# A change to a kernel

A Trainium2 kernel in raw Bass. Each change is traced through the code before it is run; then its result is given, and at the end why.

## The inputs

From the reference program:

~~~python
kernel_name = 'mk_seq_postln_d1_jaxref_r4_5e6651'
_drawn_inputs = setup_inputs
def setup_inputs(seed: int=0):
    np.random.seed(seed)
    _w = jnp.asarray
    def _L0_attn_setup():
        import math
        import jax, jax.numpy as jnp
        import numpy as np
        B, S, DIM, HEADS = (1, 512, 256, 16)
        HEAD_DIM = DIM // HEADS
        key = jax.random.key(seed)
        ks = jax.random.split(key, 6)
        scale = DIM ** (-0.5)
        x = jax.random.normal(ks[0], (B, S, DIM), jnp.float32)
        wq = jax.random.normal(ks[1], (DIM, DIM), jnp.float32) * scale
        wk = jax.random.normal(ks[2], (DIM, DIM), jnp.float32) * scale
        wv = jax.random.normal(ks[3], (DIM, DIM), jnp.float32) * scale
        wo = jax.random.normal(ks[4], (DIM, DIM), jnp.float32) * scale
        pope_bias = -jax.random.uniform(ks[5], (HEADS, HEAD_DIM), jnp.float32) * 3.0
        return {'x': x, 'wq': wq, 'wk': wk, 'wv': wv, 'wo': wo, 'pope_bias': pope_bias}
    _L0_attn_in = _L0_attn_setup()
    def _L0_ffn_setup():
        import math
        import jax, jax.numpy as jnp
        import numpy as np
        D_MODEL = 256
        D_HIDDEN = 1024
        N_EXPERTS = 8
        TOP_K = 2
        CAPACITY_FACTOR = 1.25
        key = jax.random.key(seed)
        ks = jax.random.split(key, 8)
        s = 0.02
        x = jax.random.normal(ks[0], (4, 512, D_MODEL), dtype=jnp.float32)
        router_w = jax.random.normal(ks[1], (D_MODEL, N_EXPERTS), dtype=jnp.float32) * s
        router_b = jnp.zeros((N_EXPERTS,), dtype=jnp.float32)
        w1 = jax.random.normal(ks[2], (N_EXPERTS, D_MODEL, D_HIDDEN), dtype=jnp.float32) * s
        b1 = jnp.zeros((N_EXPERTS, D_HIDDEN), dtype=jnp.float32)
        w2 = jax.random.normal(ks[3], (N_EXPERTS, D_HIDDEN, D_MODEL), dtype=jnp.float32) * s
        b2 = jnp.zeros((N_EXPERTS, D_MODEL), dtype=jnp.float32)
        return {'x': x, 'router_w': router_w, 'router_b': router_b, 'w1': w1, 'b1': b1, 'w2': w2, 'b2': b2}
    _L0_ffn_in = _L0_ffn_setup()
    _d = {'L0_attn_x': _L0_attn_in['x'], 'L0_attn_wq': _L0_attn_in['wq'], 'L0_attn_wk': _L0_attn_in['wk'], 'L0_attn_wv': _L0_attn_in['wv'], 'L0_attn_wo': _L0_attn_in['wo'], 'L0_attn_pope_bias': _L0_attn_in['pope_bias'], 'L0_ffn_router_w': _L0_ffn_in['router_w'], 'L0_ffn_router_b': _L0_ffn_in['router_b'], 'L0_ffn_w1': _L0_ffn_in['w1'], 'L0_ffn_b1': _L0_ffn_in['b1'], 'L0_ffn_w2': _L0_ffn_in['w2'], 'L0_ffn_b2': _L0_ffn_in['b2']}
    _x0 = _d['L0_attn_x']
    _d['L0_attn_x'] = jax.random.normal(jax.random.fold_in(jax.random.key(seed), 1), (4, 1024, 256), dtype=_x0.dtype)
    del _x0
    return _d
def setup_inputs(seed=0):
    import zlib
    import numpy as np
    out = dict(_drawn_inputs(seed))
    spreads = {'L0_ffn_router_b': (0.0, 0.473), 'L0_ffn_b1': (0.0, 0.8), 'L0_ffn_b2': (0.0, 0.4)}
    factors = {}
    for name, (base, spread) in spreads.items():
        noise = np.random.default_rng([zlib.crc32(name.encode()), seed]).standard_normal(out[name].shape)
        drawn = base * np.exp(spread * noise) if base else spread * noise
        out[name] = jnp.asarray(drawn.astype(out[name].dtype))
    for name, factor in factors.items():
        out[name] = (out[name] * factor).astype(out[name].dtype)
    return out
~~~

## The kernel

This version passes the check below. Parts that the changes do not touch are left out, as marked.

~~~python
from contextlib import ExitStack
import concourse.bass as bass
from concourse import mybir
F32 = mybir.dt.float32
F32R = mybir.dt.float32r
BF16 = mybir.dt.bfloat16
I32 = mybir.dt.int32
ALU = mybir.AluOpType
ACT = mybir.ActivationFunctionType
AX = mybir.AxisListType
P = 128
BATCH, SEQ, DIM, HEADS = 4, 1024, 256, 16
HD = DIM // HEADS
EXPERTS, HIDDEN = 8, 1024
TOKENS = BATCH * SEQ
CAP = -(-TOKENS * 5 // (EXPERTS * 4))
SLOTS = EXPERTS * CAP
EPS = 1e-5
PI = 3.1415927410125732
KC = DIM // P
TB = SEQ // P
GH = 4
GROUPS = HEADS // GH
HALF = SEQ // 2
STEPS = 2 * TB
NG = BATCH * GROUPS
NSTEP = NG * STEPS
ROWS = 3 * 2 * HD
BOUND = 60.0
# ... lines 30 to 35 stand in the diff
    def put(s, job):
        at.setdefault(s, []).append(job)
# ... lines 38 to 42 left out
    for grp in range(0, NG - 2, 2):
# ... lines 44 to 59 left out
TAIL = {
    False: dict(project=(8, 9, 11, 12), rstd=14, norm=15, turn=(19, 21, 23, 26), router=(20, 22, 25, 28),
                exp=29, top=30, place=31),
    True: dict(project=(4, 5, 6, 7), rstd=8, norm=9, turn=(10, 12, 14, 16), router=(11, 13, 15, 17),
# ... lines 64 to 70 stand in the diff
    for s in range(first, last + 1):
        for job in jobs.get(s, ()):
# ... lines 73 to 98 stand in the diff
        br = sb("br", [P, EXPERTS])
        tri_f = sb("tri_f", [P, P])
# ... lines 101 to 103 left out
        blocks = sb("blocks", [P, P], BF16)
        square = sb("square", [P, HALF], BF16)
# ... lines 106 to 123 stand in the diff
        prob = [sb(f"prob{i}", [P, 2 * HALF]) for i in range(NPB)]
        oraw = sb("oraw", [P, HALF])
# ... lines 126 to 132 stand in the diff
        x1T = sb("x1T", [P, 2, KC, P])
        rt = sb("rt", [P, 12, TB, EXPERTS])
        rs = sb("rs", [P, 16, TB])
        mask = sb("mask", [P, TB, EXPERTS], BF16)
        before = sb("before", [P, EXPERTS], BF16)
# ... lines 138 to 141 left out
        spsum = [ctx.enter_context(nc.psum_tensor(f"spsum{i}", [P, 2, HALF], F32)) for i in range(NSB)]
        opsum = ctx.enter_context(nc.psum_tensor("opsum", [P, HALF], F32))
        misc = ctx.enter_context(nc.psum_tensor("misc", [P, HALF], F32))
        s_wqk, s_trig, s_wv = sem("s_wqk"), sem("s_trig"), sem("s_wv")
# ... lines 146 to 152 stand in the diff
        s_full, s_free = sem("s_misc_full"), sem("s_misc_free")
        s_abs, s_soft = sem("s_abs"), sem("s_soft")
        s_split = sem("s_split")
        s_store = [sem(f"s_store{i}") for i in range(4)]
        s_square, s_over, s_flag = sem("s_square"), sem("s_over"), sem("s_flag")
        s_fill = [sem(f"s_fill{i}") for i in range(2)]
        s_score, s_exp, s_pv = sem("s_score"), sem("s_exp"), sem("s_pv")
        s_ofree, s_norm, s_aT = sem("s_ofree"), sem("s_onorm"), sem("s_aT")
        s_var, s_rstd, s_x1 = sem("s_var"), sem("s_rstd"), sem("s_x1")
        s_logit, s_gexp, s_mask, s_idx = sem("s_logit"), sem("s_gexp"), sem("s_mask"), sem("s_idx")
# ... lines 163 to 169 stand in the diff
        def tail_at(s, what):
            for b in range(BATCH):
                if s == STEPS * GROUPS * (b + 1) + TAIL[b == BATCH - 1][what]:
                    return b
            return None
# ... lines 175 to 184 stand in the diff
            sp.dma_start(br[:], br_d.to_broadcast((P, EXPERTS))).then_inc(s_const, 16)
            sp.dma_start(ident[:], ident_d).then_inc(s_const, 16)
# ... lines 187 to 194 stand in the diff
                    sp.wait_ge(s_store[i], 32 * (grp // 2 + 1))
                if grp >= 2:
                    sp.wait_ge(s_score, 2 * STEPS * (grp - 1))
                for qk, stack, terms in ((0, qst, (0, 0, 1)), (1, kst, (0, 1, 0))):
                    for r, part in enumerate(terms):
                        sp.dma_start(stack[par][2 * HD * r:2 * HD * (r + 1)].bitcast(F32),
# ... lines 201 to 207 stand in the diff
                    sp.wait_ge(g_free, (GEN + 2) * (grp + 1))
                    sp.wait_ge(s_fill[par], 112 * (grp // 2 + 1))
# ... lines 210 to 213 left out
            def gather_heads(blk):
                b, g, qh = blk // (2 * GROUPS), blk // 2 % GROUPS, blk % 2
                sp.wait_ge(s_norm, blk + 1)
                if b and blk % (2 * GROUPS) == 0:
                    sp.wait_ge(s_full, number["project", b - 1, 3] + 1)
                for j in range(GH):
# ... lines 220 to 226 stand in the diff
                b = grp // GROUPS
                if grp:
                    gather_heads(2 * grp - 1)
                if 1 <= grp < NG - 1:
# ... lines 231 to 249 stand in the diff
                u = 4 * c + i
                pool.wait_ge(s_raw, u + 1)
                if u:
                    pool.wait_ge(s_full, number["norms", (u - 1) // 4, (u - 1) % 4] + 1)
                pool.tensor_tensor(square[:], raw[:], raw[:], ALU.mult).then_inc(s_square, 1)
# ... lines 255 to 258 left out
                for part in range(2):
                    pool.dma_start(
                        split_d[qk, b, part, 8 * ct:8 * ct + 8, :, HALF * half:HALF * (half + 1)]
                        .rearrange("h (d t) n -> (h d) t n", t=2),
# ... lines 263 to 272 stand in the diff
                            disp_d, bass.IndirectOffsetOnAxis(ap=scatter_idx[:, k, t:t + 1], axis=0),
                            res[:, t, :], None, bounds_check=SLOTS - 1,
                            oob_is_err=False).then_inc(s_scat, 16)
            def normalise(blk):
                pool.wait_ge(s_sums, blk + 1)
# ... lines 278 to 289 stand in the diff
                    if job[0] == "place":
                        scatter(job[1])
            pool.wait_ge(s_scat, 16 * 2 * TB * BATCH)
            pool.wait_ge(s_x1d, 16 * BATCH)
        @block.scalar
        def _(act):
            done = [0]
# ... lines 297 to 303 left out
            def softplus(u):
                act.wait_ge(s_abs, u + 1)
                chained(act.activation(soft[:], soft[:], ACT.Exp))
                act.activation(soft[:], soft[:], ACT.Ln, bias=1.0).then_inc(s_soft, 1)
            def rstd_guess(b):
# ... lines 309 to 314 stand in the diff
            for s in range(first, last + 1):
                if 0 <= s < NSTEP:
                    for u in (2 * s, 2 * s + 1):
                        act.wait_ge(s_score, u + 1)
                        if u >= NPB:
                            act.wait_ge(s_pv, (u - NPB) // 2 + 1)
                        act.activation(prob[u % NPB][:], spsum[u % NSB][:].rearrange("p a n -> p (a n)"),
                                       ACT.Exp, scale=HD ** -0.5).then_inc(s_exp, 1)
# ... lines 323 to 328 stand in the diff
                    gates_exp(b)
        @block.tensor
        def _(pe):
# ... lines 332 to 334 left out
            def run(job):
                kind, c, i = (*job, 0)[:3]
                begin(job)
                if kind == "qk":
                    ct, qk, half = c % KC, i % 2, i // 2
# ... lines 340 to 451 left out
        def _(dve):
            links = [0]
            def link(ins):
                links[0] += 1
                ins.then_inc(s_chain, 1)
                dve.wait_ge(s_chain, links[0])
            counts = {}
            def tell(ins, s):
                counts[s.name] = counts.get(s.name, 0) + 1
                ins.then_inc(s, 1)
                dve.wait_ge(s, counts[s.name])
            link(dve.memset(ones_col[:], 1.0))
# ... lines 464 to 470 stand in the diff
            link(dve.scalar_tensor_tensor(ang[:, 2, :], ang[:, 1, :], -1.0, ang[:, 1, :], ALU.mult, ALU.min))
# ... lines 472 to 491 left out
            def split_unit(c, i):
                ct, qk, half = c % KC, i % 2, i // 2
# ... lines 494 to 500 stand in the diff
                                       table[:, :, HALF * half:HALF * (half + 1)], ALU.mult))
                if u >= 2:
                    v = u - 2
                    dve.wait_ge(s_store[v % 4], 32 * (v // 4 + 1))
                tell(dve.tensor_copy(split[u % 2][:, 0], emb[:]), s_hi)
            def read_out(job):
# ... lines 507 to 516 left out
                elif kind == "norms":
                    qk, half = i % 2, i // 2
# ... lines 519 to 529 left out
                    tell_flag()
# ... lines 531 to 541 stand in the diff
                elif kind == "turn":
# ... lines 543 to 560 left out
            def norm(b):
# ... lines 562 to 568 stand in the diff
                tell(ins, s_x1)
            def top_two(b):
                dve.wait_ge(s_gexp, b + 1)
# ... lines 572 to 577 stand in the diff
                    link(dve.tensor_tensor(rt[:, 7], g, wide(rs[:, 3 + k, :]), ALU.is_equal))
# ... lines 579 to 587 left out
            def slots(b):
# ... lines 589 to 593 left out
                for k in range(2):
                    link(dve.tensor_tensor(rt[:, 10], rt[:, 4 + k], rt[:, 8], ALU.mult))
# ... lines 596 to 604 stand in the diff
                        if b:
                            dve.wait_ge(s_scat, 16 * 2 * TB * b)
                    ins = dve.tensor_tensor(scatter_idx[:, k, :], rs[:, 8, :], rs[:, 9, :], ALU.add)
# ... lines 608 to 654 left out
def newton(dve, link, lnt):
    link(dve.tensor_tensor(lnt[:, 3, :], lnt[:, 2, :], lnt[:, 2, :], ALU.mult))
# ... lines 657 to 799 stand in the diff
            def link(ins):
# ... lines 801 to 850 stand in the diff
def kernel(L0_attn_x, L0_attn_wq, L0_attn_wk, L0_attn_wv, L0_attn_wo, L0_attn_pope_bias,
# ... lines 852 to 864 left out
    arrays = {
# ... lines 866 to 878 left out
        "trig": np.ascontiguousarray(np.tile(trig, (P // HD, 1, 1))),
        "ident": np.eye(P, dtype=np.float32),
        "tri": np.triu(np.ones((P, P), np.float32)),
# ... lines 882 to 887 stand in the diff
            for n, a in arrays.items()]
# ... lines 889 to 892 left out
~~~

## The check

Each version is built for the chip and then run in the instruction-level simulator with its race detector on. The run must end, and the outputs must be finite and agree with the reference within bounds. A version can fail by a data race, a semaphore race, a deadlock, NaN or inf, wrong values, a read of memory that it has not written, or a refusal by the build. The simulator fills memory that was never written with NaN and refuses most reads of bytes that still belong to an earlier tile. The race detector takes semaphore waits and drains, with what follows from them, as order. Queue order serves between TensorE's matmuls and transposes, except in the row-tile case below; on another engine it does not order a compute instruction's write after an earlier compute instruction's read, whatever the distance. It also counts as data races, when nothing orders them, two engines on one PSUM bank and 32-partition quadrant, reads included; two matmuls from different row tiles of one tiling mode into one bank and quadrant; and two Pool instructions in which different Q7 cores both read or both write the same 16 partitions, the cores being counted from each operand's start partition. A wait on an engine's compute instruction covers its earlier compute instructions. Most reads of SBUF or PSUM bytes last written under another tensor's name are refused, padding included.

## Change 1, to the kernel above

~~~diff
--- before.py
+++ after.py
@@ -30,6 +30,9 @@
 ST = CAP // P
 HK = HIDDEN // P
 CH = CAP // 2
+GATES = DIM
+TOKEN = DIM + EXPERTS
+WIDE = TOKEN + 1
 OOB = 2 * SLOTS
 def misc_schedule():
     at = {}
@@ -64,7 +67,7 @@
                exp=18, top=19, place=20),
 }
 def build(nc, x_d, xT_d, wq_d, wk_d, wv_d, wo_d, bias_d, wr_d, br_d, w1_d, b1_d, w2_d, b2_d,
-          trig_d, ident_d, tri_d, blocks_d, rev_d, base_d, out):
+          trig_d, ident_d, tri_d, blocks_d, rev_d, base_d, blank_d, number_d, tile_d, out):
     jobs = misc_schedule()
     first, last = min(jobs), NSTEP + TAIL[True]["place"] + 1
     number, n = {}, 0
@@ -73,26 +76,36 @@
             number[job] = n
             n += 1
     split_d = nc.dram_tensor("split_scratch", (2, BATCH, 2, HEADS, 2 * HD, SEQ), F32).ap()
-    disp_d = nc.dram_tensor("dispatched", (SLOTS, DIM), F32).ap()
-    x1_d = nc.dram_tensor("x1_scratch", (TOKENS, DIM), F32).ap()
-    eo_d = nc.dram_tensor("expert_out", (SLOTS, DIM), F32).ap()
+    disp_d = nc.dram_tensor("dispatched", (SLOTS, WIDE), F32).ap()
+    sum_d = nc.dram_tensor("sum_scratch", (TOKENS + CAP, DIM), F32).ap()
     with ExitStack() as both:
         sb2 = lambda name, shape, dt=F32: both.enter_context(nc.sbuf_tensor(name, shape, dt))
         ident = sb2("ident", [P, P])
-        gather_idx = sb2("gather_idx", [P, BATCH * TB, 2], I32)
-        gate_w = sb2("gate_w", [P, BATCH * TB, 2])
+        area_k = sb2("area_k", [P, KC * 2 * SEQ])
+        area_q = sb2("area_q", [P, GH, SEQ], F32R)
+        area_s = sb2("area_s", [P, 2 * 2 * 2 * HALF], F32R)
+        areas = (area_k, area_q, area_s)
         attention(nc, jobs, number, first, last, x_d, xT_d, wq_d, wk_d, wv_d, wo_d, bias_d, wr_d,
-                  br_d, trig_d, ident_d, tri_d, blocks_d, rev_d, base_d, split_d, disp_d,
-                  x1_d, ident, gather_idx, gate_w)
-        experts(nc, w1_d, b1_d, w2_d, b2_d, disp_d, x1_d, eo_d, ident, gather_idx, gate_w, out)
+                  br_d, trig_d, ident_d, tri_d, blocks_d, rev_d, base_d, blank_d, number_d, w1_d,
+                  w2_d, split_d, disp_d, sum_d, ident, areas)
+        experts(nc, w1_d, b1_d, w2_d, b2_d, tile_d, disp_d, sum_d, ident, areas, out)
+def weight_views(areas):
+    area_k, area_q, area_s = areas
+    raw1 = area_k[:, 0:KC * HIDDEN].rearrange("p (k n) -> p k n", k=KC)
+    raw2 = area_k[:, KC * HIDDEN:].rearrange("p (k n) -> p k n", k=HK)
+    w1s = area_s[:].rearrange("p (s k n) -> p s k n", s=2, k=KC)
+    w2s = area_q[:].rearrange("p (s a) n -> p s (a n)", s=2).rearrange("p s (k n) -> p s k n", k=HK)
+    return raw1, raw2, w1s, w2s
 def attention(nc, jobs, number, first, last, x_d, xT_d, wq_d, wk_d, wv_d, wo_d, bias_d, wr_d, br_d,
-              trig_d, ident_d, tri_d, blocks_d, rev_d, base_d, split_d, disp_d, x1_d,
-              ident, gather_idx, gate_w):
+              trig_d, ident_d, tri_d, blocks_d, rev_d, base_d, blank_d, number_d, w1_d, w2_d,
+              split_d, disp_d, sum_d, ident, areas):
     with ExitStack() as ctx:
         sb = lambda name, shape, dt=F32: ctx.enter_context(nc.sbuf_tensor(name, shape, dt))
         sem = lambda name: ctx.enter_context(nc.semaphore(name))
-        qtrig = sb("qtrig", [P, 2, SEQ])
-        ktrig = sb("ktrig", [P, KC, 2, SEQ])
+        area_k, area_q, area_s = areas
+        qtrig = sb("qtrig", [P, 2, SEQ])[:]
+        ktrig = area_k[:].rearrange("p (k t n) -> p k t n", k=KC, t=2)
+        raw1, raw2, w1s, w2s = weight_views(areas)
         wqkv = sb("wqkv", [P, 3, KC, DIM])
         woT = sb("woT", [P, KC, DIM])
         wr = sb("wr", [P, KC, EXPERTS])
@@ -106,18 +119,20 @@
         ones_col = sb("ones_col", [P, 1])
         rev = sb("rev", [P, TB, EXPERTS])
         slot_base = sb("slot_base", [P, TB, EXPERTS])
-        zeros = sb("zeros", [P, DIM])
+        blank = sb("blank", [P, WIDE])
+        token_no = sb("token_no", [P, BATCH * TB])
         ang = sb("ang", [P, 6, KC])
-        xT = sb("xT", [P, KC, SEQ])
+        xT = sb("xT", [P, KC, SEQ])[:]
         raw = sb("raw", [P, HALF])
         soft = sb("soft", [P, HALF])
         emb = sb("emb", [P, 2, HALF])
-        split = [sb(f"split{i}", [P, 2, 2, HALF], F32R) for i in range(2)]
+        split = [area_s[:, 4 * HALF * i:4 * HALF * (i + 1)].rearrange("p (s t n) -> p s t n", s=2, t=2)
+                 for i in range(2)]
         tops = sb("tops", [P, 4])
         top2 = sb("top2", [P, 3])
         over = sb("over", [P, 1])
         flags = sb("flags", [1, NG // 2], I32)
-        qst = [sb(f"qst{i}", [ROWS + 1, GH, SEQ], F32R) for i in range(2)]
+        qst = [area_q[0:ROWS + 1], sb("qst1", [ROWS + 1, GH, SEQ], F32R)[:]]
         kst = [sb(f"kst{i}", [ROWS + 1, GH, SEQ], F32R) for i in range(2)]
         val = [sb(f"val{i}", [P, TB, HEADS, HD + 1]) for i in range(2)]
         NPB, NSB = 4, 3
@@ -126,7 +141,7 @@
         oden = sb("oden", [P, HALF])
         onorm = sb("onorm", [P, HALF])
         aT = sb("aT", [P, KC, SEQ])
-        res = sb("res", [P, TB, DIM])
+        res = sb("res", [P, TB, WIDE])
         stats = sb("stats", [P, TB, 6])
         mv = sb("mv", [P, TB, 2])
         lnt = sb("lnt", [P, 5, TB])
@@ -146,7 +161,7 @@
         s_setup, s_sums = sem("s_setup"), sem("s_sums")
         s_raw, s_hi = sem("s_raw"), sem("s_hi")
         s_const, s_xT, s_res, s_zero = sem("s_const"), sem("s_xT"), sem("s_res"), sem("s_zero")
-        s_init = sem("s_init")
+        s_blank, s_w0, s_whi = sem("s_blank"), sem("s_w0"), sem("s_whi")
         s_chain = sem("s_chain")
         s_actchain = sem("s_actchain")
         s_angle, s_sin = sem("s_angle"), sem("s_sin")
@@ -163,7 +178,7 @@
         s_scat, s_x1d = sem("s_scat"), sem("s_x1d")
         g_full, g_free, g_row = sem("s_gen_full"), sem("s_gen_free"), sem("s_gen_row")
         GEN = 2 * GH * TB
-        NCONST = 8
+        NCONST = 9
         block = ctx.enter_context(nc.Block())
         def jobs_at(s):
             return jobs.get(s, ())
@@ -175,10 +190,11 @@
         @block.sync
         def _(sp):
             sp.dma_start(wqkv[:, 0], wq_d).then_inc(s_wqk, 16)
-            sp.dma_start(xT[:], xT_d[0]).then_inc(s_xT, 16)
+            sp.dma_start(xT, xT_d[0]).then_inc(s_xT, 16)
             sp.dma_start(wqkv[:, 1], wk_d).then_inc(s_wqk, 16)
             sp.dma_start(ang[:, 0, :], bias_d).then_inc(s_trig, 16)
-            sp.dma_start(qtrig[:], trig_d).then_inc(s_trig, 16)
+            sp.dma_start(qtrig, trig_d).then_inc(s_trig, 16)
+            sp.dma_start(blank[:], blank_d).then_inc(s_blank, 16)
             sp.dma_start(wqkv[:, 2], wv_d).then_inc(s_wv, 16)
             sp.dma_start(woT[:], wo_d).then_inc(s_const, 16)
             sp.dma_start(wr[:], wr_d).then_inc(s_const, 16)
@@ -187,8 +203,9 @@
             sp.dma_start(tri_f[:], tri_d).then_inc(s_const, 16)
             sp.dma_start(blocks_f[:], blocks_d).then_inc(s_const, 16)
             sp.dma_start(rev[:].rearrange("p t e -> p (t e)"), rev_d).then_inc(s_const, 16)
+            sp.dma_start(token_no[:], number_d).then_inc(s_const, 16)
             sp.dma_start(slot_base[:].rearrange("p t e -> p (t e)"), base_d).then_inc(s_const, 16)
-            sp.dma_start(res[:], x_d[0]).then_inc(s_res, 16)
+            sp.dma_start(res[:, :, 0:DIM], x_d[0]).then_inc(s_res, 16)
             def fill(grp):
                 b, h0, par = grp // GROUPS, GH * (grp % GROUPS), grp % 2
                 for i in range(4):
@@ -201,7 +218,7 @@
                                      split_d[qk, b, part, h0:h0 + GH].rearrange("h r n -> r h n")
                                      ).then_inc(s_fill[par], 16)
                 sp.dma_start(qst[par][ROWS:ROWS + 1].bitcast(F32),
-                             zeros[0:GH * SEQ // DIM, :]).then_inc(s_fill[par], 16)
+                             blank[0:GH * SEQ // DIM, 0:DIM]).then_inc(s_fill[par], 16)
                 sp.wait_ge(s_flag, grp // 2 + 1)
                 flag = sp.value_load(flags[0:1, grp // 2:grp // 2 + 1], min_val=0, max_val=P)
                 with sp.If(flag > 0):
@@ -220,7 +237,7 @@
                     r = (g % 2) * GH * HD + HD * j
                     sp.dma_start(aT[r:r + HD, g // 2, HALF * qh:HALF * (qh + 1)],
                                  onorm[32 * j:32 * j + HD, :]).then_inc(s_aT, 16)
-            sp.wait_ge(s_init, 1)
+            sp.wait_ge(s_blank, 16)
             fill(0)
             fill(1)
             for grp in range(NG):
@@ -231,19 +248,26 @@
                     fill(grp + 1)
                 if grp % GROUPS == 1 and b < BATCH - 1:
                     sp.wait_ge(s_full, number["qk", 2 * b + 1, 3] + 1)
-                    sp.dma_start(xT[:], xT_d[b + 1]).then_inc(s_xT, 16)
+                    sp.dma_start(xT, xT_d[b + 1]).then_inc(s_xT, 16)
                 if grp % GROUPS == 3 and b:
                     sp.wait_ge(s_scat, 16 * 2 * TB * b)
                     sp.wait_ge(s_x1d, 16 * b)
-                    sp.dma_start(res[:], x_d[b]).then_inc(s_res, 16)
+                    sp.dma_start(res[:, :, 0:DIM], x_d[b]).then_inc(s_res, 16)
                 gather_heads(2 * grp)
+                if grp == NG - 2:
+                    sp.wait_ge(s_hi, NG * 2)
+                    sp.dma_start(raw1, w1_d[0].rearrange("(k p) n -> p k n", p=P)).then_inc(s_w0, 16)
+                    sp.dma_start(raw2, w2_d[0].rearrange("(k p) n -> p k n", p=P)).then_inc(s_w0, 16)
             gather_heads(2 * NG - 1)
         @block.gpsimd
         def _(pool):
             def clear_slots():
-                pool.wait_ge(s_init, 1)
-                pool.dma_start(disp_d.rearrange("(p t) d -> p t d", p=P),
-                               zeros[:].unsqueeze(1).to_broadcast((P, SLOTS // P, DIM))
+                pool.wait_ge(s_blank, 16)
+                pool.dma_start(disp_d.rearrange("(t p) d -> p t d", p=P),
+                               blank[:].unsqueeze(1).to_broadcast((P, SLOTS // P, WIDE))
+                               ).then_inc(s_zero, 16)
+                pool.dma_start(sum_d[TOKENS:].rearrange("(t p) d -> p t d", p=P),
+                               blank[:, 0:DIM].unsqueeze(1).to_broadcast((P, ST, DIM))
                                ).then_inc(s_zero, 16)
             def store_split(c, i):
                 b, ct, qk, half = c // KC, c % KC, i % 2, i // 2
@@ -263,10 +287,10 @@
                         split[u % 2][:, part].bitcast(F32)).then_inc(s_store[i], 16)
             def scatter(b):
                 pool.wait_ge(s_x1, b + 1)
-                pool.dma_start(x1_d[b * SEQ:(b + 1) * SEQ].rearrange("(t p) d -> p t d", p=P),
-                               res[:]).then_inc(s_x1d, 16)
+                pool.dma_start(sum_d[b * SEQ:(b + 1) * SEQ].rearrange("(t p) d -> p t d", p=P),
+                               res[:, :, 0:DIM]).then_inc(s_x1d, 16)
                 pool.wait_ge(s_idx, b + 1)
-                pool.wait_ge(s_zero, 16)
+                pool.wait_ge(s_zero, 32)
                 for t in range(TB):
                     for k in range(2):
                         pool.indirect_dma_start(
@@ -278,12 +302,18 @@
                 if blk:
                     pool.wait_ge(s_aT, 16 * GH * blk)
                 pool.tensor_tensor(onorm[:], oraw[:], oden[:], ALU.mult).then_inc(s_norm, 1)
+            def weight_remainders():
+                for n, (raw_w, parts_w) in enumerate(((raw1, w1s), (raw2, w2s))):
+                    pool.wait_ge(s_whi, n + 1)
+                    pool.tensor_tensor(parts_w[:, 1], raw_w, parts_w[:, 0].bitcast(F32), ALU.subtract)
             for s in range(first, last + 1):
                 for job in jobs_at(s - 2):
                     if job[0] == "qk":
                         store_split(*job[1:])
                 if s == 0:
                     clear_slots()
+                if s == NSTEP + 3:
+                    weight_remainders()
                 if TB <= s - 2 <= NSTEP and (s - 2) % TB == 0:
                     normalise((s - 2) // TB - 1)
                 for job in jobs_at(s):
@@ -309,6 +339,13 @@
                 act.wait_ge(s_var, b + 1)
                 chained(act.activation(lnt[:, 1, :], lnt[:, 0, :], ACT.Ln))
                 act.activation(lnt[:, 2, :], lnt[:, 1, :], ACT.Exp, scale=-0.5).then_inc(s_rstd, 1)
+            def weight_halves():
+                act.wait_ge(s_w0, 32)
+                for i in range(4):
+                    act.wait_ge(s_store[i], 32 * NG // 2)
+                act.copy(w1s[:, 0], raw1).then_inc(s_whi, 1)
+                act.wait_ge(s_score, 2 * STEPS * (NG - 1))
+                act.copy(w2s[:, 0], raw2).then_inc(s_whi, 1)
             def gates_exp(b):
                 act.wait_ge(s_logit, b + 1)
                 act.activation(rt[:, 1], rt[:, 1], ACT.Exp).then_inc(s_gexp, 1)
@@ -323,6 +360,8 @@
                 for job in jobs_at(s - 1):
                     if job[0] == "qk":
                         softplus(4 * job[1] + job[2])
+                if s == NSTEP + 3:
+                    weight_halves()
                 if (b := tail_at(s, "rstd")) is not None:
                     rstd_guess(b)
                 if (b := tail_at(s, "exp")) is not None:
@@ -464,7 +503,6 @@
             link(dve.memset(opsum[:], 0.0))
             for i in range(2):
                 link(dve.memset(kst[i][ROWS:ROWS + 1].bitcast(F32), 1.0))
-            tell(dve.memset(zeros[:], 0.0), s_init)
             dve.wait_ge(s_trig, 32)
             link(dve.tensor_scalar(ang[:, 1, :], ang[:, 0, :], -2 * PI, 0.0, ALU.max, ALU.min))
             link(dve.tensor_scalar(ang[:, 1, :], ang[:, 1, :], PI, None, ALU.add))
@@ -494,7 +532,7 @@
                 u = 4 * c + i
                 dve.wait_ge(s_soft, u + 1)
                 tell(dve.scalar_tensor_tensor(raw[:], raw[:], 0.0, soft[:], ALU.max, ALU.add), s_raw)
-                table = qtrig[:] if qk == 0 else ktrig[:, ct]
+                table = qtrig if qk == 0 else ktrig[:, ct]
                 if u:
                     dve.wait_ge(s_split, u)
                 link(dve.tensor_tensor(emb[:], raw[:].unsqueeze(1).to_broadcast((P, 2, HALF)),
@@ -531,11 +569,11 @@
                 elif kind == "project":
                     if i == 0:
                         dve.wait_ge(s_res, 16 * (c + 1))
-                    r = res[:, 2 * i:2 * i + 2, :]
+                    r = res[:, 2 * i:2 * i + 2, 0:DIM]
                     tell(dve.tensor_tensor(r, misc[:].rearrange("p (t d) -> p t d", t=2), r, ALU.add),
                          s_free)
                     for t in (2 * i, 2 * i + 1):
-                        link(dve.bn_stats(stats[:, t, :], res[:, t, :]))
+                        link(dve.bn_stats(stats[:, t, :], res[:, t, 0:DIM]))
                         link(dve.bn_aggr(mv[:, t, :], stats[:, t, :]))
                     if i == 3:
                         tell(dve.tensor_scalar(lnt[:, 0, :], mv[:, :, 1], EPS, None, ALU.add), s_var)
@@ -562,7 +600,7 @@
                 dve.wait_ge(s_rstd, b + 1)
                 newton(dve, link, lnt)
                 for t in range(TB):
-                    ins = dve.tensor_scalar(res[:, t, :], res[:, t, :], mv[:, t, 0:1], lnt[:, 4, t:t + 1],
+                    ins = dve.tensor_scalar(res[:, t, 0:DIM], res[:, t, 0:DIM], mv[:, t, 0:1], lnt[:, 4, t:t + 1],
                                             ALU.subtract, ALU.mult)
                     if t < TB - 1:
                         link(ins)
@@ -572,6 +610,8 @@
                 link(dve.tensor_reduce(rs[:, 1, :], rt[:, 1], AX.X, ALU.add))
                 link(dve.reciprocal(rs[:, 2, :], rs[:, 1, :]))
                 link(dve.tensor_tensor(rt[:, 2], rt[:, 1], wide(rs[:, 2, :]), ALU.mult))
+                link(dve.tensor_copy(res[:, :, GATES:GATES + EXPERTS], rt[:, 2]))
+                link(dve.tensor_copy(res[:, :, TOKEN], token_no[:, TB * b:TB * (b + 1)]))
                 for k in range(2):
                     g, pick = rt[:, 2 + k], rt[:, 4 + k]
                     link(dve.tensor_reduce(rs[:, 3 + k, :], g, AX.X, ALU.max))
@@ -596,9 +636,6 @@
                     link(dve.tensor_reduce(rs[:, 7, :], rt[:, 10], AX.X, ALU.add))
                     link(dve.tensor_tensor(rt[:, 11], rt[:, 10], rt[:, 9], ALU.mult))
                     link(dve.tensor_reduce(rs[:, 8, :], rt[:, 11], AX.X, ALU.add))
-                    link(dve.tensor_tensor(gate_w[:, TB * b:TB * (b + 1), k], rs[:, 3 + k, :], rs[:, 7, :],
-                                           ALU.mult))
-                    link(dve.tensor_copy(gather_idx[:, TB * b:TB * (b + 1), k], rs[:, 8, :]))
                     link(dve.tensor_scalar(rs[:, 9, :], rs[:, 7, :], -float(OOB), float(OOB),
                                            ALU.mult, ALU.add))
                     if k == 0:
@@ -657,143 +694,184 @@
     link(dve.tensor_tensor(lnt[:, 3, :], lnt[:, 3, :], lnt[:, 0, :], ALU.mult))
     link(dve.tensor_scalar(lnt[:, 3, :], lnt[:, 3, :], -0.5, 1.5, ALU.mult, ALU.add))
     link(dve.tensor_tensor(lnt[:, 4, :], lnt[:, 2, :], lnt[:, 3, :], ALU.mult))
-def experts(nc, w1_d, b1_d, w2_d, b2_d, disp_d, x1_d, eo_d, ident, gather_idx, gate_w, out):
-    NT = BATCH * TB
+def experts(nc, w1_d, b1_d, w2_d, b2_d, tile_d, disp_d, sum_d, ident, areas, out):
+    TERMS = ((0, 0), (0, 1), (1, 0))
     with ExitStack() as ctx:
         sb = lambda name, shape, dt=F32: ctx.enter_context(nc.sbuf_tensor(name, shape, dt))
         sem = lambda name: ctx.enter_context(nc.semaphore(name))
-        w1 = [sb(f"w1_{i}", [P, KC, HIDDEN]) for i in range(2)]
-        w2 = [sb(f"w2_{i}", [P, HK, DIM]) for i in range(2)]
+        raw1, raw2, w1s_0, w2s_0 = weight_views(areas)
+        w1s = [w1s_0, sb("w1s", [P, 2, KC, HIDDEN], F32R)[:]]
+        w2s = [w2s_0, sb("w2s", [P, 2, HK, DIM], F32R)[:]]
         b1 = sb("b1", [P, EXPERTS, HK])
         b2 = sb("b2", [P, EXPERTS, DIM])
-        rows = [sb(f"rows{i}", [P, ST, DIM]) for i in range(2)]
-        xe = [sb(f"xe{i}", [P, KC, CAP]) for i in range(2)]
-        hid = [sb(f"hid{i}", [P, HK, CAP]) for i in range(1)]
+        tile_no = sb("tile_no", [P, ST])
+        rows = [sb(f"rows{i}", [P, ST, WIDE]) for i in range(2)]
+        extra = sb("extra", [P, ST])
+        add_idx = [sb(f"add_idx{i}", [P, ST], I32) for i in range(2)]
+        xe = [sb(f"xe{i}", [P, 2, KC, CAP], F32R) for i in range(2)]
+        NH = 3
+        hraw = [sb(f"hraw{i}", [P, CAP]) for i in range(NH)]
+        hid = sb("hid", [P, 2 * HK * CAP], F32R)
+        hids = hid[:].rearrange("p (s k n) -> p s k n", s=2, k=HK)
+        biased = [sb(f"biased{i}", [P, DIM]) for i in range(2)]
         eo = [sb(f"eo{i}", [P, ST, DIM]) for i in range(2)]
-        NR = 4
-        got = [sb(f"got{i}", [P, 2, DIM]) for i in range(NR)]
-        x1 = [sb(f"x1_{i}", [P, TB, DIM]) for i in range(2)]
+        area_k = areas[0]
+        half = KC * SEQ
+        y = [area_k[:, half * i:half * (i + 1)].rearrange("p (t d) -> p t d", t=TB) for i in range(2)]
+        y += [sb(f"y{i}", [P, TB, DIM])[:] for i in range(2, BATCH)]
         stats = sb("stats2", [P, TB, 6])
-        mv = sb("mv2", [P, TB, 2])
-        lnt = sb("lnt2", [P, 5, TB])
+        mv = sb("mv2", [P, BATCH, TB, 2])
+        lnt = sb("lnt2", [P, 6, TB])
+        scale = sb("scale2", [P, BATCH, TB])
+        shift = sb("shift2", [P, BATCH, TB])
         hp = [ctx.enter_context(nc.psum_tensor(f"hp{i}", [P, 2, HALF], F32)) for i in range(2)]
         yp = [ctx.enter_context(nc.psum_tensor(f"yp{i}", [P, HALF], F32)) for i in range(2)]
         tp = [ctx.enter_context(nc.psum_tensor(f"tp{i}", [P, HALF], F32)) for i in range(2)]
-        s_bias = sem("s_bias")
-        s_w = [sem(f"s_w{i}") for i in range(2)]
+        s_bias, s_w = sem("s_bias"), sem("s_w")
+        s_whi, s_wlo = sem("s_whi2"), sem("s_wlo2")
         s_rows = [sem(f"s_rows{i}") for i in range(2)]
-        s_turn, s_turned = sem("s_turn"), sem("s_turned")
-        s_h, s_gelu = sem("s_h"), sem("s_gelu")
-        s_y, s_yout = sem("s_y"), sem("s_yout")
-        s_eo = [sem(f"s_eo{i}") for i in range(2)]
-        s_got = [sem(f"s_got{i}") for i in range(NR)]
-        s_x1l = [sem(f"s_x1l{i}") for i in range(2)]
-        s_used = sem("s_used")
-        s_var, s_rstd, s_done, s_out = sem("s_var2"), sem("s_rstd2"), sem("s_done"), sem("s_out")
+        s_turn, s_xhi, s_turned = sem("s_turn"), sem("s_xhi"), sem("s_turned")
+        s_h, s_gelu, s_hhi, s_hid = sem("s_h"), sem("s_gelu"), sem("s_hhi"), sem("s_hid")
+        s_y, s_biased, s_eo, s_add = sem("s_y"), sem("s_biased"), sem("s_eo"), sem("s_add")
+        s_index = sem("s_index")
+        s_load = [sem(f"s_load{b}") for b in range(BATCH)]
+        s_var, s_rstd = sem("s_var2"), sem("s_rstd2")
+        s_scale, s_done, s_donea, s_out = sem("s_scale"), sem("s_done"), sem("s_done_act"), sem("s_out")
         s_chain, s_actchain = sem("s_chain2"), sem("s_actchain2")
         block = ctx.enter_context(nc.Block())
+        TURNS = ((0, 1), (2,), (3,), (4,), ())
         @block.sync
         def _(sp):
-            def load(e):
-                p = e % 2
+            def load_rows(e):
                 if e >= 2:
-                    sp.wait_ge(s_y, ST * (e - 1))
-                sp.dma_start(rows[p][:], disp_d[e * CAP:(e + 1) * CAP].rearrange("(t p) d -> p t d", p=P)
-                             ).then_inc(s_rows[p], 16)
-                sp.dma_start(w1[p][:], w1_d[e].rearrange("(k p) n -> p k n", p=P)).then_inc(s_w[p], 16)
-                sp.dma_start(w2[p][:], w2_d[e].rearrange("(k p) n -> p k n", p=P)).then_inc(s_w[p], 16)
-            load(0)
+                    sp.wait_ge(s_eo, ST * (e - 1))
+                sp.dma_start(rows[e % 2][:], disp_d[e * CAP:(e + 1) * CAP].rearrange("(t p) d -> p t d", p=P)
+                             ).then_inc(s_rows[e % 2], 16)
+            def load_weights(e):
+                if e >= 2:
+                    sp.wait_ge(s_wlo, 2 * (e - 1))
+                sp.dma_start(raw1, w1_d[e].rearrange("(k p) n -> p k n", p=P)).then_inc(s_w, 16)
+                sp.dma_start(raw2, w2_d[e].rearrange("(k p) n -> p k n", p=P)).then_inc(s_w, 16)
+            load_rows(0)
             sp.dma_start(b1[:], b1_d).then_inc(s_bias, 16)
+            sp.dma_start(tile_no[:], tile_d).then_inc(s_bias, 16)
+            load_weights(1)
+            load_rows(1)
             sp.dma_start(b2[:].rearrange("p e d -> p (e d)"), b2_d.to_broadcast((P, EXPERTS * DIM))
                          ).then_inc(s_bias, 16)
-            load(1)
-            for e in range(EXPERTS):
-                if e >= 1 and e + 1 < EXPERTS:
-                    load(e + 1)
-                sp.wait_ge(s_yout, ST * (e + 1))
-                sp.dma_start(eo_d[e * CAP:(e + 1) * CAP].rearrange("(t p) d -> p t d", p=P),
-                             eo[e % 2][:]).then_inc(s_eo[e % 2], 16)
-                if e < 2:
-                    sp.dma_start(x1[e][:], x1_d[e * SEQ:(e + 1) * SEQ].rearrange("(t p) d -> p t d", p=P)
-                                 ).then_inc(s_x1l[e], 16)
+            for e in range(2, EXPERTS):
+                load_weights(e)
+                load_rows(e)
+            sp.wait_ge(s_add, 16 * ST * EXPERTS)
+            for b in range(BATCH):
+                sp.dma_start(y[b], sum_d[b * SEQ:(b + 1) * SEQ].rearrange("(t p) d -> p t d", p=P)
+                             ).then_inc(s_load[b], 16)
             for b in range(BATCH):
                 sp.wait_ge(s_done, b + 1)
-                sp.dma_start(out[b].rearrange("(t p) d -> p t d", p=P), x1[b % 2][:]).then_inc(s_out, 16)
-                if b + 2 < BATCH:
-                    sp.wait_ge(s_out, 16 * (b + 1))
-                    sp.dma_start(x1[b % 2][:],
-                                 x1_d[(b + 2) * SEQ:(b + 3) * SEQ].rearrange("(t p) d -> p t d", p=P)
-                                 ).then_inc(s_x1l[b % 2], 16)
+                sp.wait_ge(s_donea, b + 1)
+                sp.dma_start(out[b].rearrange("(t p) d -> p t d", p=P), y[b]).then_inc(s_out, 16)
             sp.wait_ge(s_out, 16 * BATCH)
         @block.gpsimd
         def _(pool):
-            for i in range(2):
-                pool.wait_ge(s_eo[i], 16 * EXPERTS // 2)
-            for t in range(NT):
-                if t >= NR:
-                    pool.wait_ge(s_used, t - NR + 1)
-                for k in range(2):
+            def weight_remainders(e):
+                for n, (raw_w, parts_w) in enumerate(((raw1, w1s[e % 2]), (raw2, w2s[e % 2]))):
+                    pool.wait_ge(s_whi, 2 * (e - 1) + n + 1)
+                    pool.tensor_tensor(parts_w[:, 1], raw_w, parts_w[:, 0].bitcast(F32),
+                                       ALU.subtract).then_inc(s_wlo, 1)
+            for e in range(EXPERTS):
+                if e + 1 < EXPERTS:
+                    weight_remainders(e + 1)
+                pool.wait_ge(s_index, e + 1)
+                if e:
+                    pool.wait_ge(s_add, 16 * ST * e)
+                for t in range(ST):
+                    pool.wait_ge(s_eo, ST * e + t + 1)
                     pool.indirect_dma_start(
-                        got[t % NR][:, k, :], None, eo_d,
-                        bass.IndirectOffsetOnAxis(ap=gather_idx[:, t, k:k + 1], axis=0),
-                        bounds_check=SLOTS - 1, oob_is_err=False).then_inc(s_got[t % NR], 16)
+                        sum_d, bass.IndirectOffsetOnAxis(ap=add_idx[e % 2][:, t:t + 1], axis=0),
+                        eo[e % 2][:, t, :], None, bounds_check=TOKENS + CAP - 1,
+                        compute_op=ALU.add).then_inc(s_add, 16)
         @block.tensor
         def _(pe):
-            turns = 0
-            def turn(e):
-                nonlocal turns
+            def turn(e, t):
+                n = ST * e + t
                 pe.wait_ge(s_rows[e % 2], 16 * (e // 2 + 1))
-                for t in range(ST):
-                    if turns >= 2:
-                        pe.wait_ge(s_turned, turns - 1)
-                    for k in range(KC):
-                        ins = pe.transpose(tp[turns % 2][:, P * k:P * (k + 1)],
-                                           rows[e % 2][:, t, P * k:P * (k + 1)], ident[:])
-                    ins.then_inc(s_turn, 1)
-                    turns += 1
-            turn(0)
+                if n >= 2:
+                    pe.wait_ge(s_turned, n - 1)
+                for k in range(KC):
+                    ins = pe.transpose(tp[n % 2][:, P * k:P * (k + 1)],
+                                       rows[e % 2][:, t, P * k:P * (k + 1)], ident[:])
+                ins.then_inc(s_turn, 1)
+            for t in range(ST):
+                turn(0, t)
             for e in range(EXPERTS):
-                pe.wait_ge(s_w[e % 2], 32 * (e // 2 + 1))
+                if e:
+                    pe.wait_ge(s_wlo, 2 * e)
                 pe.wait_ge(s_turned, ST * (e + 1))
                 for m in range(HK):
                     n = HK * e + m
                     if n >= 2:
                         pe.wait_ge(s_gelu, n - 1)
                     for k in range(KC):
-                        for h in range(2):
-                            ins = pe.matmul(hp[n % 2][:, h, 0:CH], w1[e % 2][:, k, P * m:P * (m + 1)],
-                                            xe[e % 2][:, k, CH * h:CH * (h + 1)],
-                                            start=k == 0, stop=k == KC - 1)
+                        for i, (a, b) in enumerate(TERMS):
+                            for h in range(2):
+                                ins = pe.matmul(hp[n % 2][:, h, 0:CH],
+                                                w1s[e % 2][:, b, k, P * m:P * (m + 1)],
+                                                xe[e % 2][:, a, k, CH * h:CH * (h + 1)],
+                                                start=k == 0 and i == 0, stop=k == KC - 1 and i == 2)
                     ins.then_inc(s_h, 1)
-                if e + 1 < EXPERTS:
-                    turn(e + 1)
-                pe.wait_ge(s_gelu, HK * (e + 1))
                 for t in range(ST):
+                    if e + 1 < EXPERTS:
+                        for tt in TURNS[t]:
+                            turn(e + 1, tt)
                     n = ST * e + t
                     if n >= 2:
-                        pe.wait_ge(s_yout, n - 1)
+                        pe.wait_ge(s_biased, n - 1)
                     for m in range(HK):
-                        ins = pe.matmul(yp[n % 2][:, 0:DIM], hid[0][:, m, P * t:P * (t + 1)],
-                                        w2[e % 2][:, m, :], start=m == 0, stop=m == HK - 1)
+                        if t == 0:
+                            pe.wait_ge(s_hid, HK * e + m + 1)
+                        for i, (a, b) in enumerate(TERMS):
+                            ins = pe.matmul(yp[n % 2][:, 0:DIM], hids[:, a, m, P * t:P * (t + 1)],
+                                            w2s[e % 2][:, b, m, :], start=m == 0 and i == 0,
+                                            stop=m == HK - 1 and i == 2)
                     ins.then_inc(s_y, 1)
         @block.scalar
         def _(act):
-            done = [0]
-            act.wait_ge(s_bias, 32)
+            def weight_half(e, n):
+                raw_w, parts_w = ((raw1, w1s[e % 2]), (raw2, w2s[e % 2]))[n]
+                act.wait_ge(s_w, 32 * e)
+                if e >= 2:
+                    act.wait_ge(s_y, ST * (e - 1))
+                act.copy(parts_w[:, 0], raw_w).then_inc(s_whi, 1)
+            act.wait_ge(s_bias, 48)
             for e in range(EXPERTS):
                 for m in range(HK):
                     n = HK * e + m
                     act.wait_ge(s_h, n + 1)
-                    if m == 0 and e:
-                        act.wait_ge(s_y, ST * e)
-                    act.activation(hid[0][:, m, :].rearrange("p (h n) -> p h n", h=2), hp[n % 2][:, :, 0:CH],
+                    if n >= NH:
+                        act.wait_ge(s_hid, n - NH + 1)
+                    act.activation(hraw[n % NH][:].rearrange("p (h n) -> p h n", h=2), hp[n % 2][:, :, 0:CH],
                                    ACT.Gelu, bias=b1[:, e, m:m + 1]).then_inc(s_gelu, 1)
+                    if e + 1 < EXPERTS and m in (2, 4):
+                        weight_half(e + 1, m // 2 - 1)
+                for t in range(ST):
+                    act.wait_ge(s_biased, ST * e + t + 1)
+                    if t == 0 and e >= 2:
+                        act.wait_ge(s_add, 16 * ST * (e - 1))
+                    act.mul(eo[e % 2][:, t, :], biased[(ST * e + t) % 2][:],
+                            rows[e % 2][:, t, GATES + e:GATES + e + 1]).then_inc(s_eo, 1)
             act.preload_act_table_set("natural_log_exp_and_others")
+            def normalise(b):
+                act.wait_ge(s_scale, b + 1)
+                for t in range(TB // 2, TB):
+                    ins = act.activation(y[b][:, t, :], y[b][:, t, :], ACT.Identity,
+                                         bias=shift[:, b, t:t + 1], scale=scale[:, b, t:t + 1])
+                ins.then_inc(s_donea, 1)
             for b in range(BATCH):
                 act.wait_ge(s_var, b + 1)
                 act.activation(lnt[:, 1, :], lnt[:, 0, :], ACT.Ln).then_inc(s_actchain, 1)
                 act.wait_ge(s_actchain, b + 1)
                 act.activation(lnt[:, 2, :], lnt[:, 1, :], ACT.Exp, scale=-0.5).then_inc(s_rstd, 1)
+                normalise(b)
         @block.vector
         def _(dve):
             links = [0]
@@ -801,50 +879,66 @@
                 links[0] += 1
                 ins.then_inc(s_chain, 1)
                 dve.wait_ge(s_chain, links[0])
-            turns = 0
-            def turned(e):
-                nonlocal turns
+            def turned(e, t):
+                n = ST * e + t
+                if t == 0 and e >= 2:
+                    dve.wait_ge(s_h, HK * (e - 1))
+                dve.wait_ge(s_turn, n + 1)
+                src = tp[n % 2][:, 0:DIM].rearrange("p (k n) -> p k n", k=KC)
+                hi, lo = (xe[e % 2][:, i, :, P * t:P * (t + 1)] for i in range(2))
+                dve.tensor_copy(hi, src).then_inc(s_xhi, 1)
+                dve.wait_ge(s_xhi, n + 1)
+                dve.tensor_tensor(lo, src, hi.bitcast(F32), ALU.subtract).then_inc(s_turned, 1)
+            def index(e):
+                dve.wait_ge(s_rows[e % 2], 16 * (e // 2 + 1))
+                token = rows[e % 2][:, :, TOKEN]
+                if e >= 2:
+                    dve.wait_ge(s_add, 16 * ST * (e - 1))
+                link(dve.scalar_tensor_tensor(extra[:], token, float(TOKENS), tile_no[:], ALU.is_ge, ALU.mult))
+                dve.tensor_tensor(add_idx[e % 2][:], extra[:], token, ALU.add).then_inc(s_index, 1)
+                dve.wait_ge(s_index, e + 1)
+            for t in range(ST):
+                turned(0, t)
+            dve.wait_ge(s_bias, 48)
+            for e in range(EXPERTS):
+                for m in range(HK):
+                    n = HK * e + m
+                    dve.wait_ge(s_gelu, n + 1)
+                    if m == 0 and e:
+                        dve.wait_ge(s_y, ST * e)
+                    dve.tensor_copy(hids[:, 0, m], hraw[n % NH][:]).then_inc(s_hhi, 1)
+                    dve.wait_ge(s_hhi, n + 1)
+                    dve.tensor_tensor(hids[:, 1, m], hraw[n % NH][:], hids[:, 0, m].bitcast(F32),
+                                      ALU.subtract).then_inc(s_hid, 1)
+                    if m == 1:
+                        index(e)
                 for t in range(ST):
-                    if t == 0 and e >= 2:
-                        dve.wait_ge(s_h, HK * (e - 1))
-                    dve.wait_ge(s_turn, turns + 1)
-                    dve.tensor_copy(xe[e % 2][:, :, P * t:P * (t + 1)],
-                                    tp[turns % 2][:, 0:DIM].rearrange("p (k n) -> p k n", k=KC)
-                                    ).then_inc(s_turned, 1)
-                    turns += 1
-            turned(0)
-            dve.wait_ge(s_bias, 32)
-            for e in range(EXPERTS):
-                if e + 1 < EXPERTS:
-                    turned(e + 1)
-                if e >= 2:
-                    dve.wait_ge(s_eo[e % 2], 16 * (e // 2))
-                for t in range(ST):
+                    if e + 1 < EXPERTS:
+                        for tt in TURNS[t]:
+                            turned(e + 1, tt)
                     n = ST * e + t
                     dve.wait_ge(s_y, n + 1)
-                    dve.tensor_tensor(eo[e % 2][:, t, :], yp[n % 2][:, 0:DIM], b2[:, e, :], ALU.add
-                                      ).then_inc(s_yout, 1)
+                    if n >= 2:
+                        dve.wait_ge(s_eo, n - 1)
+                    dve.tensor_tensor(biased[n % 2][:], yp[n % 2][:, 0:DIM], b2[:, e, :], ALU.add
+                                      ).then_inc(s_biased, 1)
             for b in range(BATCH):
-                dve.wait_ge(s_x1l[b % 2], 16 * (b // 2 + 1))
+                dve.wait_ge(s_load[b], 16)
                 for t in range(TB):
-                    n = TB * b + t
-                    dve.wait_ge(s_got[n % NR], 32 * (n // NR + 1))
-                    row = x1[b % 2][:, t, :]
-                    link(dve.scalar_tensor_tensor(row, got[n % NR][:, 0, :], gate_w[:, n, 0:1], row,
-                                                  ALU.mult, ALU.add))
-                    dve.scalar_tensor_tensor(row, got[n % NR][:, 1, :], gate_w[:, n, 1:2], row,
-                                             ALU.mult, ALU.add).then_inc(s_used, 1)
-                    dve.wait_ge(s_used, n + 1)
-                    link(dve.bn_stats(stats[:, t, :], row))
-                    link(dve.bn_aggr(mv[:, t, :], stats[:, t, :]))
-                dve.tensor_scalar(lnt[:, 0, :], mv[:, :, 1], EPS, None, ALU.add).then_inc(s_var, 1)
+                    link(dve.bn_stats(stats[:, t, :], y[b][:, t, :]))
+                    link(dve.bn_aggr(mv[:, b, t, :], stats[:, t, :]))
+                dve.tensor_scalar(lnt[:, 0, :], mv[:, b, :, 1], EPS, None, ALU.add).then_inc(s_var, 1)
                 dve.wait_ge(s_var, b + 1)
                 dve.wait_ge(s_rstd, b + 1)
                 newton(dve, link, lnt)
-                for t in range(TB):
-                    ins = dve.tensor_scalar(x1[b % 2][:, t, :], x1[b % 2][:, t, :], mv[:, t, 0:1],
-                                            lnt[:, 4, t:t + 1], ALU.subtract, ALU.mult)
-                    if t < TB - 1:
+                link(dve.tensor_copy(scale[:, b], lnt[:, 4, :]))
+                dve.scalar_tensor_tensor(shift[:, b], mv[:, b, :, 0], -1.0, scale[:, b], ALU.mult, ALU.mult
+                                         ).then_inc(s_scale, 1)
+                dve.wait_ge(s_scale, b + 1)
+                for t in range(TB // 2):
+                    ins = dve.tensor_scalar(y[b][:, t, :], y[b][:, t, :], scale[:, b, t:t + 1],
+                                            shift[:, b, t:t + 1], ALU.mult, ALU.add)
+                    if t < TB // 2 - 1:
                         link(ins)
                 ins.then_inc(s_done, 1)
                 dve.wait_ge(s_done, b + 1)
@@ -882,6 +976,9 @@
         "blocks": np.kron(np.eye(P // HD, dtype=np.float32), np.ones((HD, HD), np.float32)),
         "rev": np.tile(EXPERTS - e, (P, TB)).astype(np.float32),
         "base": np.tile(e * CAP - 1, (P, TB)).astype(np.float32),
+        "blank": np.pad(TOKENS + np.arange(P, dtype=np.float32)[:, None], ((0, 0), (TOKEN, 0))),
+        "number": np.arange(TOKENS, dtype=np.float32).reshape(BATCH * TB, P).T.copy(),
+        "tile": np.tile(P * np.arange(ST, dtype=np.float32), (P, 1)),
     }
     nc = bacc.Bacc("TRN2", target_bir_lowering=False, num_devices=1)
     args = [nc.dram_tensor(f"in_{n}", a.shape, mybir.dt.from_np(a.dtype), kind="ExternalInput").ap()
~~~

### Trace

1. Hunks in order.
- Constants GATES=256, TOKEN=264, WIDE=265.
- `build`: `disp_d` is 265 wide; `sum_d` has 4096+640 rows and replaces `x1_d`/`eo_d`; the three areas outlive `attention`.
- `attention`: `ktrig`, `split` and `qst[0]` become views of the areas; `blank` replaces `zeros`; `token_no` is new; `res` widens; `s_init` becomes `s_blank`; NCONST becomes 9.
- SP: loads expert 0's weights at grp 14. Pool: two clears, a wider scatter, `weight_remainders`. Act: `weight_halves`. DVE: the memset of `zeros`, the gate products and `gather_idx` go; gates and token numbers go into `res`.
- `experts`: split-F32R matmuls, accumulating scatter, layer norm shared by DVE and Act.
- Arrays `blank`, `number`, `tile`.

2. Constants. `s_const` DMAs are woT, wr, br, ident, tri, blocks, rev, token_no and slot_base: 9, equal to NCONST. `blank` pads 264 zero columns on the left, so column 264 is 4096+p and the parts used as zeros (`0:DIM`) are zero. `number` transposed gives `token_no[p, 8b+t]` = 128(8b+t)+p, the `sum_d` row that `scatter(b)` writes for that token.

3. Removed `s_init`. Did it also order the DVE memset of `kst` row 96 before PE? It went DVE, SP, `s_fill`, PE. The fill still begins with `sp.wait_ge(s_store[i], 32 * (grp // 2 + 1))`; the stores follow DVE's split work, which follows the linked memsets on DVE. The order survives through `s_store`. `blank` itself is covered by `s_blank` 16 on both SP and Pool.

4. `res` columns 256..264. They are written in `top_two(b)`. Could scatter b-1 still be reading? SP waits `s_scat` 256b before loading `x_d[b]`, DVE waits `s_res` at project 0, and top_two follows. Scatter b waits `s_idx` b+1, after the linked copies. The `sum_d` store reads only `0:DIM`. The gate was `rs[:, 3 + k]` times the keep flag; `rs[:, 3]` is the maximum of `rt[:, 2]`, the probability now stored. Lines 579 to 587 are left out, so any change to `rs[:, 3 + k]` there cannot be checked.

5. Weights of expert 0. SP waits `s_hi` 32; there are 8 values of c times 4 units, so every emb (the reader of `ktrig`) is finished before `raw1`/`raw2` land in `area_k`. Sizes: 2048+2048 fills 4096. Act waits `s_w0` 32 and `s_store[i]` 256 (8 times 32 each), which frees all of `area_s`. For `area_q` it waits `s_score` 480: groups 0..14 at 32 each, and group 14 is the last on `qst[0]`. Pool's remainders wait `s_whi` 1 and 2, inheriting both. Deadlock? SP reaches the loads after `gather_heads(28)`, needing nothing from step NSTEP+3; Act's waits have producers already past. No cycle.

6. `weight_remainders` has no increment, and PE uses expert 0's weights with no wait. Is it ordered? Pool issues it before the last `place`, then the first Block ends. The order rests on the Block boundary, whose code is not printed. Load 1 over `area_k` rests on the same boundary. The old code also reused SBUF across that boundary, though with waits on its own data, so this remains a modest risk.

7. Weight ring. `weight_half(e, n)` waits `s_w` 32e and `s_y` 5(e-1): for e=2, 64 and 5, so expert 0's y matmuls are over before slot 0 is rewritten. `load_weights(2)` waits `s_wlo` 2, both remainders of expert 1. PE waits `s_wlo` 2e. For e=7: Act writes at expert 6, Pool's iteration 6 makes it 14, PE waits 14. Pool's iteration 6 begins after adds of expert 5, which need `s_index` 6, `s_add` 400 and expert 5's `s_eo`. No cycle.

8. Rows and transposes. `load_rows(2)` waits `s_eo` 5, which follows Act's gate reads, DVE's `index(0)` and PE's turns. TURNS covers tiles 0..4 on PE and DVE alike. PE n=6 waits `s_turned` 5; DVE gives 6 after PE's n=5. For e=2 DVE waits `s_h` 8 before rewriting `xe[0]`. `tp`, `hp` and `yp` take 2+4+2=8 banks, alternating under `s_turned`, `s_gelu`, `s_biased`.

9. Hidden layer. Act n=3 writes `hraw[0]` after `s_hid` 1. `hids` for e waits `s_y` 5e. PE waits `s_hid` 8e+m+1. `biased[n % 2]` waits `s_eo` n-1, i.e. n-2 scaled. Each group starts at k or m 0, term 0 only, and each h has its own 2 KiB bank, so no group clears another's bits; the Trainium skill makes the zero region exactly one bank by quadrants.

10. Accumulating scatter. The Trainium skill says that duplicate indices in one indirect DMA lose addends, and that overlapping accumulates need the earlier semaphore. Within one expert a token appears once, since its two picks differ. Empty slots give 4096+p plus 128t from `extra`: distinct, at most 4735, inside `sum_d`. They add gate 0 times a finite value onto the rows cleared under `s_zero` 32. Between experts Pool waits `s_add` 80e before issuing e, so the totals are full ones. `add_idx` and `eo` slots are reused after 80(e-1): for e=2, 80, expert 0's five adds.

11. Final norm. SP waits 640, then loads `y[0]` and `y[1]` into `area_k`; the last raw reads precede through `s_wlo` 14, PE, DVE, Act, Pool. Name and size (2048 each) agree. DVE links all bn_stats before `s_scale`; Act then writes t 4..7, DVE t 0..3. `lnt` reuse follows `s_rstd`. SP waits both `s_done` and `s_donea`. shift = -mean times scale is the same formula.

12. Space. Attention drops `gather_idx` and `gate_w` (512 B) and adds about 450 B. Experts: areas 48, weights 32, b2 8, rows 10.4, xe 20, hraw 7.5, hid 40, biased 2, eo 10, y 16, small 2: about 196 KiB, below 208. Partition starts are 0; Pool touches only SBUF; the cast-free F32 accumulate is issued from GpSimd, as required.

13. No fault followed to an end. The riskiest new access is the accumulate into `sum_d`, closed by `pool.wait_ge(s_add, 16 * ST * e)` and the distinct indices; next is the Block boundary of step 6. The forecast is that the version passes.

Verdict before the run: it passes the check (chance of passing: 77 in 100).

### Result

The version passed the check.

## Why change 1 passed

A near version failed with a semaphore race:

~~~text
SemaphoreRace: DVE (I-16348) waits for semaphore $168 s_load >= 16, which can be met by SP (I-13107) (incremented it to 16) and also by SP (I-13110) (incremented it to 64): on hardware the wait may pass after either.
~~~

From that version to this one:

~~~diff
--- before.py
+++ after.py
@@ -735,5 +735,6 @@
         s_y, s_biased, s_eo, s_add = sem("s_y"), sem("s_biased"), sem("s_eo"), sem("s_add")
         s_index = sem("s_index")
-        s_load, s_var, s_rstd = sem("s_load"), sem("s_var2"), sem("s_rstd2")
+        s_load = [sem(f"s_load{b}") for b in range(BATCH)]
+        s_var, s_rstd = sem("s_var2"), sem("s_rstd2")
         s_scale, s_done, s_donea, s_out = sem("s_scale"), sem("s_done"), sem("s_done_act"), sem("s_out")
         s_chain, s_actchain = sem("s_chain2"), sem("s_actchain2")
@@ -765,5 +766,5 @@
             for b in range(BATCH):
                 sp.dma_start(y[b], sum_d[b * SEQ:(b + 1) * SEQ].rearrange("(t p) d -> p t d", p=P)
-                             ).then_inc(s_load, 16)
+                             ).then_inc(s_load[b], 16)
             for b in range(BATCH):
                 sp.wait_ge(s_done, b + 1)
@@ -923,5 +924,5 @@
                                       ).then_inc(s_biased, 1)
             for b in range(BATCH):
-                dve.wait_ge(s_load, 16 * (b + 1))
+                dve.wait_ge(s_load[b], 16)
                 for t in range(TB):
                     link(dve.bn_stats(stats[:, t, :], y[b][:, t, :]))
~~~

After `sp.wait_ge(s_add, 16 * ST * EXPERTS)`, which is 640, SP issues four loads of `y[b]` with no wait between them, so all four can be in flight. DVE takes up batch 0 while the later ones may still be landing.

The line that keeps this right is `s_load = [sem(f"s_load{b}") for b in range(BATCH)]`, with `.then_inc(s_load[b], 16)` and `dve.wait_ge(s_load[b], 16)`. Each wait has exactly one DMA that can meet it.

The near version used one `s_load` and waited for `16 * (b + 1)`. The message names DVE's wait for 16 and two SP increments, to 16 and to 64. Likely these are the loads of batch 0 and batch 3.

The Trainium skill gives the rule: a DMA's 16 counts come from engines that finish independently. A wait can therefore pass on a later load's counts while `y[0]` is partly stale. It asks for one semaphore per in-flight slot.

Shared semaphores remain safe where every increment that a wait does not count is ordered after that wait or after the increments it counts: `s_w` at 32e, `s_bias` at 48, `s_add` at 80e and `s_out` at 64.

The trace in hindsight. The forecast was right. Steps 7 and 10 carry most of it: the full totals on `s_w`, `s_wlo` and `s_add`, and the distinct scatter rows.

The trace missed the place the near version broke. Step 11 says "SP waits 640, then loads" and never tests which DMA can meet DVE's wait; step 13 ranks the accumulate riskiest instead.

Step 6 rested on the unprinted Block boundary and step 4 on left-out lines for the gate. The pass settles both for the simulator; the chip was not run.

To carry over. When a change issues several DMAs back to back and a consumer takes them up one at a time, check that each has its own semaphore. A shared one serves only where every increment that a wait does not count is ordered after that wait or after the increments it counts.
